# A change to a kernel

A Trainium2 kernel in raw Bass. Each change is traced through the code before it is run; then its result is given, and at the end why.

## The inputs

From the reference program:

~~~python
kernel_name = 'mk_conv_attn_hybrid_d2_conv_nchw384_bd3b13'
~~~

The reference program's inputs, by name, type and shape:

~~~text
x: float32 [8, 384, 32, 32]
L0_conv_norm_w: float32 [384]
L0_conv_in_proj_w: float32 [768, 384]
L0_conv_conv1d_w: float32 [384, 4]
L0_conv_conv1d_b: float32 [384]
L0_conv_x_proj_w: float32 [56, 384]
L0_conv_dt_proj_w: float32 [384, 24]
L0_conv_dt_proj_b: float32 [384]
L0_conv_A_log: float32 [384, 16]
L0_conv_D_param: float32 [384]
L0_conv_out_proj_w: float32 [384, 384]
L0_conv_scale_mod: float32 [1]
L0_conv_dw_w: float32 [384, 3, 3]
L0_conv_dw_b: float32 [384]
L0_conv_res_scale: float32 [1]
L1_attn_Wq: float32 [384, 384]
L1_attn_bq: float32 [384]
L1_attn_Wk: float32 [384, 384]
L1_attn_bk: float32 [384]
L1_attn_Wv: float32 [384, 384]
L1_attn_bv: float32 [384]
L1_attn_Wo: float32 [384, 384]
L1_attn_bo: float32 [384]
L1_ffn_c_fc_1: float32 [1536, 32]
L1_ffn_c_fc_2: float32 [1, 12]
L1_ffn_c_proj_1: float32 [32, 1536]
L1_ffn_c_proj_2: float32 [12, 1]
~~~

## The kernel

This version passes the check below. Parts that the changes do not touch are left out, as marked.

~~~python
from contextlib import ExitStack
import concourse.bass as bass
from concourse import mybir
F32 = mybir.dt.float32
BF16 = mybir.dt.bfloat16
ALU = mybir.AluOpType
ACT = mybir.ActivationFunctionType
AX = mybir.AxisListType.X
NB, C, HH, WW = 8, 384, 32, 32
L = HH * WW
KT = C // 128
HALF = L // 2
NS = 16
NTAP = 4
RANK = 24
NH, DH = 6, 64
QT = L // 128
FF = 1536
NF = FF // 128
KI = 32
WP = WW + 2
UP = L + 2 * (NTAP - 1)
ROWS = 2 * NS * KT
DROWS = NS * KT
VK = KT - 1
NG2 = 2 * NS
NHB = 5
YIN = 16 * 2 * NS
LAG = 2
# ... lines 30 to 41 stand in the diff
ITEMS = (
# ... lines 43 to 54 stand in the diff
def slots():
    total = sum(w for _, _, w in ITEMS)
    out, at = [[] for _ in range(ROWS)], 0.0
    for kind, n, w in ITEMS:
        out[min(ROWS - 1, int(at * ROWS / total))].append((kind, n))
        at += w
# ... lines 61 to 67 stand in the diff
    return [(kind, n) for kind, n in SLOTS[r] if kind in STEP or layer1 and (more or kind not in NEXT)]
def hybrid_block(nc, x, chan, scal, k128, k32, w_in, w_x, w_dt, w_out, wq, wk, wv, wo, fc1, fc2, pr1, pr2, kept, bc_rows, out):
    with ExitStack() as ctx:
        def sb(name, shape, dt=F32):
            return ctx.enter_context(nc.sbuf_tensor(name, shape, dt))
        def sem(name):
            return ctx.enter_context(nc.semaphore(name))
        vec = sb("vec", [128, KT, NV])
        consts = sb("consts", [128, 256])
        ident, ones_c = consts[:, 0:128], consts[:, 128:256]
        ident_bf = sb("ident_bf", [128, 128], BF16)
        causal_bf = sb("causal_bf", [128, 128], BF16)
# ... lines 80 to 82 left out
        w_qp, w_ko, v_w = (sb(n, [128, KT, C]) for n in ("w_qp", "w_ko", "v_w"))
        q_w, op_w = w_qp, w_qp
        k_w, o_w = w_ko, w_ko
        fc_bf = sb("fc_bf", [128, FF], BF16)
        mixed = sb("mixed", [128, C])
        dt_w = [mixed[32:32 + RANK, 0:C], mixed[96:96 + RANK, 0:C]]
        kout_w = mixed[64:64 + KI, 0:C]
# ... lines 90 to 96 stand in the diff
        uc_b = sb("uc_b", [128, KT, L])
        y = sb("y", [128, KT, L])
        zs = sb("zs", [128, KT, L])
        hb = [sb(f"hb{i}", [128, L]) for i in range(NHB)]
        b_row = [sb(f"b_row{i}", [128, L]) for i in range(2)]
        c_row = [sb(f"c_row{i}", [128, L]) for i in range(2)]
        narrow = sb("narrow", [128, L])
# ... lines 104 to 106 left out
        early = du_f[:, 0, 0:256]
        xa = sb("xa", [128, KT, L])
        xn_area = sb("xn_area", [128, KT * L])
        area0 = sb("area0", [128, KT * HH * WP + KT * 2 * WP])
        area1 = sb("area1", [128, KT * UP])
        area2 = sb("area2", [128, KT * L])
        prob = sb("prob", [128, L])
        pt = sb("pt", [128, L])
        xr_a, xr_b, xr_rest = pt[:, 0:HALF].bitcast(BF16), pt[:, HALF:L].bitcast(BF16), prob
        def tiled(area):
            return area[:, 0:KT * L].rearrange("p (k t) -> p k t", k=KT)
        ip_w = xn_area[:, 0:KT * 2 * C].rearrange("p (k e) -> p k e", k=KT)
        xnp = area0[:, :].rearrange("p (k h w) -> p k h w", k=KT, h=HH + 2)
        up = area1[:, :].rearrange("p (k t) -> p k t", k=KT)
        uc_f = tiled(area2)
        xnext, xsq, rstd = tiled(area2), tiled(area1), prob
        gate = du_f
        soft = [[hb[0], hb[1], hb[2]], [tiled(area1)[:, k, :] for k in range(KT)]]
        uc = [uc_f, uc_b]
        du = [du_f, uc_b]
# ... lines 127 to 135 stand in the diff
        bc_raw = [pt[64 * d:64 * d + 32, :] for d in range(2)]
        pS = pW[:, 0:2, :].rearrange("p b t -> p (b t)")
        pT = pW[:, 2:4, :].rearrange("p b t -> p (b t)")
        dt_bank = [pBC[0], pBC[1], pS, pT, pS, pT]
        consts_in, prep_act, prep_dve, prep_pe, prep_pool, fc_split = (
            sem(n) for n in ("consts_in", "prep_act", "prep_dve", "prep_pe", "prep_pool", "fc_split"))
        x_in, xn_in, win_in, out_dma, kept_out, kept_in = (
            sem(n) for n in ("x_in", "xn_in", "win_in", "out_dma", "kept_out", "kept_in"))
# ... lines 144 to 150 left out
        dt_ready, relu_done, sp_abs, sp_exp, sp_ready, delta_ready, du_ready = (
            sem(n) for n in ("dt_ready", "relu_done", "sp_abs", "sp_exp", "sp_ready", "delta_ready", "du_ready"))
        da_ready, m1_done, scan_done, m2_done = (
            sem(n) for n in ("da_ready", "m1_done", "scan_done", "m2_done"))
        y_in = [sem(f"y_in{k}") for k in range(KT)]
        bc_out = [sem(f"bc_out{d}") for d in range(2)]
        b_in = [sem(f"b_in{i}") for i in range(2)]
        c_in = [sem(f"c_in{i}") for i in range(2)]
        q_in, k_in, op_in, o_in = (sem(n) for n in ("q_in", "k_in", "op_in", "o_in"))
# ... lines 160 to 169 stand in the diff
        def at(per, b, n):
            v = b * per + n
# ... lines 172 to 181 stand in the diff
            iteration(0, True, False, True)
            with eng.Fori(1, NB - 1) as b:
                iteration(b, True, True, True)
            iteration(NB - 1, True, True, False)
            iteration(NB, False, True, False)
        def rows():
# ... lines 188 to 192 left out
        def _(sp):
# ... lines 194 to 197 left out
            for dst, src in ((vec[:, :, :], chan.rearrange("(k p) v -> p k v", p=128)),
                             (consts[:, :], k128[:, 0:256]), (early[:, :], k128[:, 256:512]),
                             (small[0:1, 0:2], scal[:, :]),
                             (prob[0:KI, 0:2 * C], k32[:, :]),
                             (small[0:12, 2:3], fc2[:, :]),
                             (small[0:12, 3:4], pr2[:, :]),
                             (xp_w[:, :, :], w_x.rearrange("(k p) e -> p k e", p=128)),
                             (dt_w[0], w_dt[:, :]), (dt_w[1], w_dt[:, :]),
# ... lines 206 to 217 stand in the diff
            def load_rows(b, g):
                d, n, s = g // NS, g % NS, g % 2
                sp.wait_ge(m1_done, at(ROWS, b, KT * (g - 1)))
                if g in (0, NS):
                    sp.wait_ge(bc_out[d], at(16, b, 16))
                sp.dma_start(b_row[s][:, :], bc_rows[d, n:n + 1, :].broadcast_to([128, L])).then_inc(b_in[s], 16)
                sp.wait_ge(m2_done, at(ROWS, b, KT * (g - 1)))
                sp.dma_start(c_row[s][:, :], bc_rows[d, NS + n:NS + n + 1, :].broadcast_to([128, L]))\
# ... lines 226 to 244 stand in the diff
                elif (kind, n) == ("mlp_out", 1):
                    sp.wait_ge(x2_ready, at(2, a, 2))
                    sp.dma_start(out[a].rearrange("(k p) t -> p k t", p=128), xa[:, :, :]).then_inc(out_dma, 16)
            def iteration(b, layer0, layer1, more):
                if layer0:
                    sp.wait_ge(xa_ready, at(6, b, 0))
                    sp.dma_start(xres[:, :, :], x[b].rearrange("(k p) t -> p k t", p=128)).then_inc(x_in, 16)
                    store_rows(b, 0)
                    load_rows(b, 0)
                    load_rows(b, 1)
                    sp.wait_ge(xres_ready, at(3, b, 3))
                    sp.dma_start(kept.rearrange("(k p) t -> p k t", p=128), xres[:, :, :]).then_inc(kept_out, 16)
# ... lines 257 to 262 stand in the diff
                            load_rows(b, g)
                        for r in range(KT * (g - 2), KT * (g - 1)):
                            for kind, n in beside(r, layer1, more):
                                beside_rows(kind, n, b, more)
                    sp.wait_ge(da_ready, at(ROWS, b, ROWS))
                    sp.wait_ge(kept_out, at(16, b, 16))
                    sp.dma_start(xres[:, :, :], kept.rearrange("(k p) t -> p k t", p=128)).then_inc(kept_in, 16)
# ... lines 270 to 276 left out
            sp.wait_ge(out_dma, 16 * NB)
            sp.wait_ge(win_in, 16 * (NB - 1))
            sp.wait_ge(xn_in, 16 * NB)
            sp.wait_ge(x_in, 16 * NB)
            sp.wait_ge(kept_out, 16 * NB)
            sp.wait_ge(kept_in, 16 * NB)
            sp.wait_ge(q_in, 16 * NB)
# ... lines 284 to 290 stand in the diff
            rep = prob[0:12, C:2 * C]
            for k in range(KT):
                pe.matmul(pW[:, 0, k:k + 1], rep[:, 128 * k:128 * k + 128], small[0:12, 2:3], start=True, stop=True)
# ... lines 294 to 300 stand in the diff
                    mm = pe.matmul(bank, w[:, k, cols], src[:, k, toks], start=(k == 0), stop=(k == KT - 1))
                mm.then_inc(done, 1)
            def in_project(b, part):
                if part == 0:
                    pe.wait_ge(xn_ready, at(3, b, 3))
                    pe.wait_ge(rstd_ready, at(1, b, 1))
                    pe.wait_ge(win_in, 16 if isinstance(b, int) else at(16, b, 0))
                else:
                    pe.wait_ge(xa_ready, at(6, b, 0))
                for t in range(6 * part, 6 * part + 6):
# ... lines 311 to 315 left out
                    for k in range(KT):
                        mm = pe.matmul(pW[:, t % 4, :], ip_w[:, k, 128 * m:128 * m + 128],
# ... lines 318 to 320 left out
            def average(bank, src, toks, done):
                for k in range(KT):
                    mm = pe.matmul(bank, ones_c, src[:, k, toks], start=(k == 0), stop=(k == KT - 1))
                mm.then_inc(done, 1)
            def step_size(b, d, k):
                g = KT * d + k
                pe.wait_ge(xd_evac, at(4, b, (1, 1, 2, 4, 4, 4)[g]))
                if g < 2:
                    pe.wait_ge(m2_done, at(ROWS, b, 0))
                if g >= 4:
                    pe.wait_ge(relu_done, at(6, b, g - 1))
                    pe.wait_ge(sp_abs, at(6, b, g - 1))
                for c in range(2):
# ... lines 334 to 369 stand in the diff
                    step_size(b, 1, n)
                elif kind == "ln_mean":
                    for c in range(2):
                        if n == 0:
                            pe.wait_ge(xa_ready, at(6, a, 6))
                            pe.wait_ge(relu_done, at(6, latest(b), 6))
                            pe.wait_ge(sp_abs, at(6, latest(b), 6))
# ... lines 377 to 379 left out
                elif kind == "ln_var":
                    for c in range(2):
                        pe.wait_ge(ln_sq, at(4, a, 2 * n + c + 1))
                        average(pW[:, 2 * c + 1, :], sq_of[n],
                                slice(c * HALF, (c + 1) * HALF), ln_var)
                elif kind == "proj":
                    if n == 0:
                        pe.wait_ge(q_in, at(16, a, 16))
                    elif n == 6:
# ... lines 389 to 397 stand in the diff
                                slice(c * HALF, (c + 1) * HALF), pj_ready)
                    else:
                        j = n - 12
                        for k in range(KT):
# ... lines 402 to 443 stand in the diff
                            slice(c * HALF, (c + 1) * HALF), wo_ready)
                elif kind == "mlp_in":
                    pe.wait_ge(ln_xn, at(2, a, 2))
                    pe.wait_ge(ln_xp, at(2, a, 2))
                    for c in range(2):
                        for k in range(KT):
                            mm = pe.matmul(pW[:, c, :], kin_w[:, k, :],
                                           xn2[:, k, c * HALF:(c + 1) * HALF], start=(k == 0), stop=(k == KT - 1))
                        mm.then_inc(xr_ready, 1)
                elif kind == "mlp":
# ... lines 454 to 456 left out
                    def hidden():
# ... lines 458 to 462 left out
                        for f in range(FGRP):
# ... lines 464 to 466 left out
                            mm = pe.matmul(pW[:, f, :], fc_bf[0:2 * KI, 128 * ft:128 * ft + 128],
# ... lines 468 to 471 left out
                    if q >= 1:
# ... lines 473 to 475 left out
                        for f in range(FGRP):
                            ft = FGRP * (q - 1) + f
                            mm = pe.matmul(pW[0:KI, 3, :], pr_w[:, ft, :], hid[:, (g - 1) % 2, f, :],
                                           start=(ft == 0), stop=(ft == NF - 1))
                        mm.then_inc(r_done, 1)
                elif kind == "mlp_out":
                    pe.wait_ge(r_evac, at(2, a, n + 1))
                    for m in range(KT):
                        mm = pe.matmul(pW[:, m, :], kout_w[:, 128 * m:128 * m + 128],
# ... lines 485 to 492 left out
            def iteration(b, layer0, layer1, more):
                if layer0:
# ... lines 495 to 499 left out
                    for d in range(2):
                        pe.wait_ge(uc_ready, at(6, b, 3 * d + 3))
                        for c in range(2):
                            for k in range(KT):
                                mm = pe.matmul(pW[0:56, 2 * d + c, :], xp_w[:, k, :],
# ... lines 505 to 533 left out
        def _(act):
# ... lines 535 to 567 left out
            def tap(b, j):
# ... lines 569 to 576 left out
                dst = gate[:, VK, :] if j == 0 else hb[j % 2][:, :]
                act.activation(dst.rearrange("p (h w) -> p h w", w=WW), win, ACT.Identity,
                               bias=vec[:, VK, V_DWB:V_DWB + 1] if j == 0 else 0.0,
# ... lines 580 to 589 left out
            def item(kind, n, b, early):
# ... lines 591 to 593 left out
                elif kind == "step_in" and not early:
# ... lines 595 to 597 left out
                    act.activation(delta[1][:, n, :], dt_bank[KT + n][:, :], ACT.Relu,
                                   bias=vec[:, n, V_DTB:V_DTB + 1]).then_inc(relu_done, 1)
# ... lines 600 to 609 left out
                elif kind == "ln_scale" and early:
# ... lines 611 to 613 left out
                    for c in range(2):
                        act.wait_ge(ln_var, at(4, a, 2 * n + c + 1))
                        act.activation(prob[:, c * HALF:(c + 1) * HALF], pW[:, 2 * c + 1, :], ACT.Ln,
                                       bias=eps5).then_inc(ln_log, 1)
                    for c in range(2):
                        act.wait_ge(ln_log, at(4, a, 2 * n + c + 1))
                        act.activation(prob[:, c * HALF:(c + 1) * HALF], prob[:, c * HALF:(c + 1) * HALF], ACT.Exp,
                                       scale=-0.5).then_inc(ln_rs, 1)
# ... lines 622 to 628 stand in the diff
                        if n >= 6:
                            act.wait_ge(delta_ready, at(6, latest(b), 6))
                        if n < 6:
                            ev = act.activation(qT[:, m, toks], bank, ACT.Identity, bias=bq_s[:, m:m + 1], scale=0.125)
# ... lines 633 to 671 stand in the diff
                    g = c * NFG + q
                    if q < NFG:
                        act.wait_ge(fc_ready, at(2 * NFG, a, g + 1))
                        if g >= 2:
                            act.wait_ge(r_done, at(2 * NFG, a, g - 1))
                        act.activation(hid[:, g % 2, :, :], pW[:, 0:FGRP, :], ACT.Gelu).then_inc(h_ready, 1)
                    else:
                        act.wait_ge(r_done, at(2 * NFG, a, g))
                        act.copy(rr[:, c * HALF:(c + 1) * HALF], pW[0:KI, 3, :]).then_inc(r_evac, 1)
                elif kind == "next_square" and early:
                    act.wait_ge(xn_in, at(16, b + 1, 16))
                    act.wait_ge(xr_ready, at(2, b, 0))
                    act.wait_ge(cv_step, at(24, b + 1, 0))
                    for k in range(KT):
# ... lines 686 to 692 stand in the diff
            def iteration(b, layer0, layer1, more):
                if layer0:
                    if isinstance(b, int) and b == 0:
# ... lines 696 to 705 left out
                    for d in range(2):
                        for k in range(KT):
                            act.wait_ge(cv_step, at(24, b, 12 * d + 9 + k + 1))
                            act.activation(uc[d][:, k, :], uc[d][:, k, :], ACT.Silu,
                                           bias=vec[:, k, V_CB:V_CB + 1]).then_inc(uc_ready, 1)
# ... lines 711 to 742 left out
        def _(dve):
# ... lines 744 to 757 left out
            dve.tensor_scalar(vec[:, :, V_A:V_A + NS], vec[:, :, V_A:V_A + NS], -1.0, None, ALU.mult)
            dve.tensor_scalar(bq_s, vec[:, :, V_BQ], 0.125, None, ALU.mult)
            dve.wait_ge(prep_pe, 1)
            for k in range(KT):
                dve.tensor_scalar(kin_w[:, k, :].rearrange("p (q i) -> p q i", q=4),
# ... lines 763 to 768 stand in the diff
            dve.tensor_tensor(g_col, small[:, 8:9], small[:, 9:10], ALU.mult).then_inc(prep_dve, 1)
            dve.wait_ge(prep_dve, 2)
            def relu(b, k):
                dve.wait_ge(sp_abs, at(6, b, k + 1))
                dve.wait_ge(da_ready, at(ROWS, b, 0))
                dve.tensor_scalar(delta[0][:, k, :], dt_bank[k][:, :], vec[:, k, V_DTB:V_DTB + 1], 0.0,
                                  ALU.add, ALU.max).then_inc(relu_done, 1)
# ... lines 776 to 835 left out
            def scan_row(b, r, n, k, d):
# ... lines 837 to 839 left out
                dve.tensor_tensor_scan(flow(d, buf), flow(d, buf), flow(d, hb[r % NHB][:, :]), 0.0,
                                       ALU.mult, ALU.add).then_inc(scan_done, 1)
            def output_row(b, r, n, k, d):
                g = NS * d + n
                if k == 0:
                    dve.wait_ge(c_in[g % 2], at(16 * NS, b, 16 * (g // 2 + 1)))
# ... lines 846 to 851 stand in the diff
                    soft_sum(b, 1, n)
                    times_u(b, 1, n)
                elif kind == "ln_mean" and not early:
                    for c in range(2):
                        toks = slice(c * HALF, (c + 1) * HALF)
                        if n == 0:
                            dve.wait_ge(ip_ready, at(12, latest(b), 12))
                        dve.wait_ge(ln_mean, at(4, a, 2 * n + c + 1))
                        dve.tensor_tensor(lnx_of[n][:, :, toks], xa[:, :, toks],
                                          pW[:, 2 * c:2 * c + 1, :].broadcast_to([128, KT, HALF]),
                                          ALU.subtract).then_inc(ln_xc, 1)
                elif kind == "ln_scale" and not early:
                    toks = slice(0, HALF)
                    dve.wait_ge(ln_rs, at(4, a, 2 * n + 1))
# ... lines 866 to 892 stand in the diff
                    dve.wait_ge(wo_ready, at(6, a, n + 1))
                    dve.scalar_tensor_tensor(out=xa[:, m, toks], in0=pW[:, n % 4, :], scalar=vec[:, m, V_BO:V_BO + 1],
                                             in1=xa[:, m, toks], op0=ALU.add, op1=ALU.add).then_inc(wo_add, 1)
                elif kind == "mlp_in" and not early:
                    dve.wait_ge(xr_step, at(5, a, 1))
                    dve.tensor_tensor(xr_rest[:, :], pS, xr_a, ALU.subtract).then_inc(xr_step, 1)
# ... lines 899 to 965 left out
                        item(kind, i, b, False)
            samples(dve, iteration)
        @block.gpsimd
# ... lines 969 to 978 stand in the diff
                                       prob[:, toks].unsqueeze(1).broadcast_to([128, KT, HALF]), ALU.mult)\
                        .then_inc(ln_xp, 1)
            def input_row(b, r, n, k, d):
# ... lines 982 to 1040 left out
def kernel(**inputs):
# ... lines 1042 to 1045 left out
    at = {n[8:]: np.asarray(v) for n, v in inputs.items() if n.startswith("L1_attn_")}
# ... lines 1047 to 1067 left out
    for name, a in arrays.items():
        a = np.ascontiguousarray(a)
        feed[f"in_{name}"] = a
        args.append(nc.dram_tensor(f"in_{name}", a.shape, mybir.dt.from_np(a.dtype), kind="ExternalInput").ap())
# ... lines 1072 to 1077 left out
~~~

## The check

Each version is built for the chip and then run in the instruction-level simulator with its race detector on. The run must end, and the outputs must be finite and agree with the reference within bounds. A version can fail by a data race, a semaphore race, a deadlock, NaN or inf, wrong values, a read of memory that it has not written, or a refusal by the build. The simulator fills memory that was never written with NaN and refuses most reads of bytes that still belong to an earlier tile. The race detector takes semaphore waits and drains, with what follows from them, as order. Queue order serves between TensorE's matmuls and transposes, except in the row-tile case below; on another engine it does not order a compute instruction's write after an earlier compute instruction's read, whatever the distance. It also counts as data races, when nothing orders them, two engines on one PSUM bank and 32-partition quadrant, reads included; two matmuls from different row tiles of one tiling mode into one bank and quadrant; and two Pool instructions in which different Q7 cores both read or both write the same 16 partitions, the cores being counted from each operand's start partition. A wait on an engine's compute instruction covers its earlier compute instructions. Most reads of SBUF or PSUM bytes last written under another tensor's name are refused, padding included.

## Change 1, to the kernel above

~~~diff
--- before.py
+++ after.py
@@ -30,12 +30,41 @@
 (V_NW, V_CB, V_DTB, V_D, V_DWB, V_BQ, V_BK, V_BV, V_BO) = range(9)
 V_CW, V_DW, V_A = 9, 13, 22
 NV = V_A + NS
-GROUPS = []
-for _h in range(0, NH, 2):
-    for _g in (_h, _h + 1):
-        GROUPS += [[(_g, QT - 1, 0)]] + [[(_g, i, 0), (_g, QT - 2 - i, 128 * (i + 1))] for i in range(QT // 2 - 1)]
-    GROUPS.append([(_h, QT // 2 - 1, 0), (_h + 1, QT // 2 - 1, HALF)])
-NG = len(GROUPS)
+SFILL = [
+    [(3, 0, 512)], [(1, 0, 256), (5, 512, 256)], [(2, 0, 256), (6, 512, 256)],
+    [(0, 0, 128), (2, 256, 128), (4, 512, 128), (6, 768, 128)],
+    [(4, 0, 512)], [(5, 0, 512)], [(6, 0, 512)], [(7, 0, 512)], [(7, 512, 512)],
+]
+SLOT = [(12, 1), (4, 17), (8, 17), (0, 9), (16, 1), (20, 1), (24, 1), (28, 1), (29, 1)]
+TFILL = [
+    [(0, 0, 512)], [(1, 128, 384), (3, 384, 128)], [(0, 512, 512)], [(2, 256, 256), (6, 768, 256)],
+    [(1, 512, 512)], [(2, 512, 512)], [(3, 512, 512)], [(4, 512, 512)], [(5, 640, 384), (7, 896, 128)],
+]
+NQ = len(SFILL)
+NF9 = NH * NQ
+AHEAD, BEHIND, NPB = NQ + 1, 2, 3
+STEPS = [[("S", 2 * i), ("S", 2 * i + 1)] for i in range(AHEAD // 2)]
+STEPS[-1].append(("M", 0))
+for _g in range(NF9):
+    _step = [("T", _g)]
+    if _g + AHEAD < NF9:
+        _step.append(("S", _g + AHEAD))
+    if _g % NQ == NQ - 1 and _g + 1 < NF9:
+        _step.append(("M", _g // NQ + 1))
+    if _g >= BEHIND:
+        _step.append(("V", _g - BEHIND))
+    STEPS.append(_step)
+STEPS.append([("V", _g) for _g in range(NF9 - BEHIND, NF9)])
+NSTEP = len(STEPS)
+VW = 3 * DH * KT
+LEAD = AHEAD // 2
+TILES = [op for step in STEPS for op in step if op[0] != "V"]
+TILE_AT = {op: t for t, op in enumerate(TILES)}
+DONE_AT = {}
+for _s, _step in enumerate(STEPS):
+    for _kind, _g in _step:
+        if _kind == "V" and _g % NQ in (3, NQ - 1):
+            DONE_AT.setdefault(min(_s + 1, NSTEP - 1), []).append((_g // NQ, int(_g % NQ == NQ - 1), _g))
 NPJ = 20
 FGRP = 3
 NFG = NF // FGRP
@@ -43,12 +72,12 @@
     [("step_bc", 0, 0.5)] + [("step_in", k, 0.5) for k in range(KT)]
     + [("step_log", 0, 1.0)] + [("step_sum", k, 0.4) for k in range(KT)]
     + [("ln_mean", 0, 0.8), ("ln_var", 0, 0.9), ("ln_scale", 0, 0.765)]
-    + [("proj", t, (0.75, 0.75, 0.75, 0.75)[t // 6]) for t in range(NPJ)]
-    + [x for p in range(NG + 1) for x in (("scores", p, 0.9), ("values", p, 0.9))]
-    + [("ctx_t", g, 0.4) for g in range(6)]
+    + [("proj", t, 0.75) for t in range(12)]
+    + [x for i in range(4) for x in (("proj", 12 + 2 * i, 0.6), ("proj", 13 + 2 * i, 0.6), ("att", i, 0.6))]
+    + [("att", i, 0.6 if i < LEAD else 0.95) for i in range(4, NSTEP)]
     + [("wo", t, 0.75) for t in range(6)]
     + [("ln_mean", 1, 0.8), ("ln_var", 1, 0.9), ("ln_scale", 1, 0.9), ("mlp_in", 0, 1.395)]
-    + [x for c in range(2) for x in [("mlp", c * (NFG + 1) + q, 1.6 if q < NFG else 1.6) for q in range(NFG + 1)]
+    + [x for c in range(2) for x in [("mlp", c * (NFG + 1) + q, 1.3) for q in range(NFG + 1)]
        + [("mlp_out", c, 0.7)]]
     + [("next_square", 0, 0.8), ("next_mean", 0, 1.0), ("next_norm", 0, 1.0)]
 )
@@ -61,7 +90,6 @@
     return out
 SLOTS = slots()
 NEXT = ("next_square", "next_mean", "next_norm")
-CROWDED = [n for n in range(1, NG + 1) if any({("values", n - 1), ("scores", n)} <= set(row) for row in SLOTS)]
 STEP = ("step_bc", "step_in", "step_log", "step_sum")
 ALONE = [(kind, n) for kind, n, _ in ITEMS if kind not in NEXT + STEP]
 def beside(r, layer1, more):
@@ -90,7 +118,10 @@
         pr_w = sb("pr_w", [128, NF, KI])
         kin_w = sb("kin_w", [128, KT, 4 * KI])
         small = sb("small", [128, 64])
-        stat = sb("stat", [128, 3, 4])
+        peak = sb("peak", [128, 2, QT, 4])
+        nm, nm_rest = (sb(n, [128, QT]) for n in ("nm", "nm_rest"))
+        nm_parts = sb("nm_parts", [128, QT, 3], BF16)
+        one_bf = sb("one_bf", [4, 1], BF16)
         xres = sb("xres", [128, KT, L])
         delta = [sb("delta", [128, KT, L]), xres]
         du_f = sb("du_f", [128, KT, L])
@@ -127,9 +158,17 @@
         xn1, xn2 = tiled(xn_area), tiled(area1)
         sq_of = [tiled(area0), tiled(area2)]
         lnx_of = [xn1, xn2]
-        qT, kT, ctxT = tiled(area0), tiled(area1), tiled(area0)
-        vtok = area2[:, :].rearrange("p (j c) -> p j c", j=QT)
-        ctxk = xn_area[:, :].rearrange("p (j c) -> p j c", j=QT)
+        qT, kT, ctxT = tiled(area0), tiled(area1), tiled(xn_area)
+        w_spare = w_qp[:, :, :].rearrange("p k c -> p (k c)")
+        vpair = [area2[:, VW * j:VW * j + VW] for j in range(5)]            + [w_spare[:, VW * j:VW * j + VW] for j in range(2)] + [narrow[:, 0:VW]]
+        v_ones = [t.rearrange("p (j m c) -> p j m c", m=KT, c=3 * DH)[:, :, :, DH:2 * DH]
+                  for t in (area2[:, 0:5 * VW], w_spare, narrow[:, 0:VW])]
+        shift = [area0[:, KT * L:KT * L + HALF // 2].bitcast(BF16), narrow[:, VW:VW + HALF // 2].bitcast(BF16)]
+        expT = [prob[:, 0:HALF], prob[:, HALF:L], pt[:, 0:HALF]]
+        rinv = [pt[DH * i:DH * i + DH, HALF:L] for i in range(2)]
+        def values_of(h, j):
+            v0 = 3 * DH * (h // 2) + DH * (h % 2)
+            return vpair[j][:, v0:v0 + 2 * DH]
         hid = area0[:, 0:2 * FGRP * HALF].rearrange("p (s f t) -> p s f t", s=2, f=FGRP)
         pBC = [ctx.enter_context(nc.psum_tensor(f"pBC{i}", [128, L], F32)) for i in range(2)]
         pW = ctx.enter_context(nc.psum_tensor("pW", [128, 4, HALF], F32))
@@ -160,10 +199,11 @@
         yz_ready, op_ready, xa_ready = (sem(n) for n in ("yz_ready", "op_ready", "xa_ready"))
         ln_mean, ln_xc, ln_sq, ln_var, ln_log, ln_rs, ln_xn, ln_xp = (
             sem(n) for n in ("ln_mean", "ln_xc", "ln_sq", "ln_var", "ln_log", "ln_rs", "ln_xn", "ln_xp"))
-        pj_ready, pj_evac, s_ready, nmax_ready, p_ready, tr_ready, pt_ready, pv_done, rinv_ready, ctx_ready = (
-            sem(n) for n in ("pj_ready", "pj_evac", "s_ready", "nmax_ready", "p_ready", "tr_ready", "pt_ready",
-                             "pv_done", "rinv_ready", "ctx_ready"))
-        ct_ready, ct_evac, wo_ready, wo_add = (sem(n) for n in ("ct_ready", "ct_evac", "wo_ready", "wo_add"))
+        pj_ready, pj_evac, s_ready, s_read, nm_step, m_ready, m_evac, t_ready, exp_ready, pv_done = (
+            sem(n) for n in ("pj_ready", "pj_evac", "s_ready", "s_read", "nm_step", "m_ready", "m_evac", "t_ready",
+                             "exp_ready", "pv_done"))
+        rinv_ready, ctx_ready, wo_ready, wo_add, v_one = (
+            sem(n) for n in ("rinv_ready", "ctx_ready", "wo_ready", "wo_add", "v_one"))
         xr_ready, xr_step, fc_ready, h_ready, r_done, r_evac, fo_ready, x2_ready = (
             sem(n) for n in ("xr_ready", "xr_step", "fc_ready", "h_ready", "r_done", "r_evac", "fo_ready",
                              "x2_ready"))
@@ -172,10 +212,14 @@
             return max(v, 0) if isinstance(v, int) else v
         def alone(b):
             return isinstance(b, int) and b == NB
-        def scores_bank(b, n):
-            return pBC[0] if alone(b) and n % 2 else pS
-        def prob_bank(b, half):
-            return pBC[1][:, half * HALF:(half + 1) * HALF] if alone(b) else pW[:, 2 + half, :]
+        def tile_banks(b):
+            rows = [pW[:, 0, :], pW[:, 1, :]]
+            return rows + [t[:, c * HALF:(c + 1) * HALF] for t in pBC for c in range(2)] if alone(b) else rows
+        def tile_bank(b, op):
+            banks = tile_banks(b)
+            return banks[TILE_AT[op] % len(banks)]
+        def proj_bank(n):
+            return pW[:, n % 4 if n < 12 else 2 + n % 2, :]
         def latest(b):
             return min(b, NB - 1) if isinstance(b, int) else b
         def samples(eng, iteration):
@@ -206,12 +250,12 @@
                              (v_w[:, :, :], wv.rearrange("(k p) e -> p k e", p=128)),
                              (fc_raw[0:KI, :], fc1[:, :]), (fc_raw[KI:2 * KI, :], fc1[:, :]),
                              (fc_raw[2 * KI:3 * KI, :], fc1[:, :]), (fc_raw[3 * KI:4 * KI, :], fc1[:, :]),
-                             (pr_w[:, :, :], pr1.rearrange("(f p) i -> p f i", p=128))):
+                             (pr_w[:, :, :], pr1.rearrange("(f p) i -> p f i", p=128)),
+                             (o_w[:, :, :], wo.rearrange("(k p) e -> p k e", p=128))):
                 sp.dma_start(dst, src).then_inc(consts_in, 16)
             def load_weight(dst, src, landed):
                 sp.dma_start(dst[:, :, :], src.rearrange("(k p) e -> p k e", p=128)).then_inc(landed, 16)
             load_weight(op_w, w_out, op_in)
-            load_weight(k_w, wk, k_in)
             def store_rows(b, d):
                 sp.wait_ge(xd_evac, at(4, b, 2 * d + 2))
                 sp.dma_start(bc_rows[d], bc_raw[d]).then_inc(bc_out[d], 16)
@@ -226,19 +270,17 @@
                   .then_inc(c_in[s], 16)
             def beside_rows(kind, n, b, more):
                 a = b - 1
-                if (kind, n) == ("proj", 5):
-                    sp.wait_ge(pj_ready, at(NPJ, a, 6))
-                    if not alone(b):
-                        load_weight(op_w, w_out, op_in)
-                elif (kind, n) == ("proj", 11):
+                if (kind, n) == ("proj", 11):
                     sp.wait_ge(pj_ready, at(NPJ, a, 12))
                     load_weight(o_w, wo, o_in)
-                elif (kind, n) == ("ctx_t", 5) and more:
-                    sp.wait_ge(ct_evac, at(6, a, 6))
-                    sp.dma_start(ip_w, w_in.rearrange("(k p) e -> p k e", p=128)).then_inc(win_in, 16)
+                elif (kind, n) == ("wo", 0) and not alone(b):
+                    sp.wait_ge(pv_done, at(NF9, a, NF9))
+                    load_weight(op_w, w_out, op_in)
                 elif (kind, n) == ("wo", 5) and not alone(b):
                     sp.wait_ge(wo_ready, at(6, a, 6))
                     load_weight(k_w, wk, k_in)
+                    if more:
+                        sp.dma_start(ip_w, w_in.rearrange("(k p) e -> p k e", p=128)).then_inc(win_in, 16)
                 elif (kind, n) == ("ln_var", 1) and more:
                     sp.wait_ge(ln_var, at(4, a, 4))
                     load_next(b + 1)
@@ -257,6 +299,8 @@
                     if more and not layer1:
                         sp.wait_ge(du_ready, at(6, b, 3))
                         load_next(b + 1)
+                        sp.wait_ge(prep_pe, 1)
+                        load_weight(k_w, wk, k_in)
                     store_rows(b, 1)
                     for g in range(2, NG2 + 2):
                         if g < NG2:
@@ -284,7 +328,7 @@
             sp.wait_ge(k_in, 16 * NB)
             sp.wait_ge(op_in, 16 * NB)
             sp.wait_ge(o_in, 16 * NB)
-        NCONST = 16 * 16
+        NCONST = 16 * 17
         @block.tensor
         def _(pe):
             pe.wait_ge(consts_in, NCONST)
@@ -294,7 +338,12 @@
             pe.matmul(pW[0:KI, 1, 0:C], small[0:12, 3:4].broadcast_to([12, KI]), rep, start=True, stop=True)
             pe.wait_ge(prep_pool, 1)
             pe.matmul(pW[:, 2, 0:2], small[0:1, 32:33].broadcast_to([1, 128]), small[0:1, 0:2],
-                      start=True, stop=True).then_inc(prep_pe, 1)
+                      start=True, stop=True)
+            for m in range(KT):
+                for k in range(KT):
+                    mm = pe.matmul(pW[:, 3, m:m + 1], o_w[:, k, 128 * m:128 * m + 128], vec[:, k, V_BV:V_BV + 1],
+                                   start=(k == 0), stop=(k == KT - 1))
+            mm.then_inc(prep_pe, 1)
             pe.wait_ge(prep_dve, 1)
             def project(bank, w, cols, src, toks, done):
                 for k in range(KT):
@@ -334,36 +383,71 @@
                     mm = pe.matmul(dt_bank[g][:, c * HALF:(c + 1) * HALF], dt_w[d][:, 128 * k:128 * k + 128],
                                    dtr[d][:, c * HALF:(c + 1) * HALF], start=True, stop=True)
                 mm.then_inc(dt_ready, 1)
+            def bank_free(b, op):
+                a, t = b - 1, TILE_AT[op] - len(tile_banks(b))
+                if t < 0:
+                    pe.wait_ge(pj_evac, at(NPJ, a, 12))
+                    if alone(b):
+                        pe.wait_ge(m2_done, at(ROWS, a, ROWS))
+                else:
+                    kind, n = TILES[t]
+                    if kind == "S":
+                        pe.wait_ge(s_read, at(NF9, a, n + 1))
+                    elif kind == "M":
+                        pe.wait_ge(m_evac, at(NH, a, n + 1))
+                    else:
+                        pe.wait_ge(exp_ready, at(NF9, a, n + 1))
             def scores(b, n):
-                a, bank = b - 1, scores_bank(b, n)
-                pe.wait_ge(pj_evac, at(NPJ, a, NPJ))
-                if alone(b):
-                    pe.wait_ge(m2_done, at(ROWS, a, ROWS))
-                    if n >= 2:
-                        pe.wait_ge(p_ready, at(NG, a, n - 1))
-                elif n:
-                    pe.wait_ge(p_ready, at(NG, a, n))
-                for h, i, c0 in GROUPS[n]:
-                    p0, end = DH * (h % 2), c0 + 128 * (i + 1)
-                    q = qT[p0:p0 + DH, h // 2, 128 * i:128 * i + 128]
-                    for lo, hi in ((c0, min(end, HALF)), (max(c0, HALF), end)):
-                        if lo < hi:
-                            pe.matmul(bank[:, lo:hi], q, kT[p0:p0 + DH, h // 2, lo - c0:hi - c0],
-                                      start=True, stop=hi != end)
-                    mm = pe.matmul(bank[:, end - 128:end], ident_bf[:, :], causal_bf[:, :], start=False, stop=True)
+                h, bank, at0 = n // NQ, tile_bank(b, ("S", n)), 0
+                p0 = DH * (h % 2)
+                bank_free(b, ("S", n))
+                for i, k0, w in SFILL[n % NQ]:
+                    diagonal = k0 + w == 128 * (i + 1)
+                    mm = pe.matmul(bank[:, at0:at0 + w], qT[p0:p0 + DH, h // 2, 128 * i:128 * i + 128],
+                                   kT[p0:p0 + DH, h // 2, k0:k0 + w], start=True, stop=not diagonal)
+                    at0 += w
+                    if diagonal:
+                        mm = pe.matmul(bank[:, at0 - 128:at0], ident_bf[:, :], causal_bf[:, :], start=False, stop=True)
                 mm.then_inc(s_ready, 1)
-            def transpose_prob(b, g):
-                a = b - 1
-                pe.wait_ge(p_ready, at(NG, a, g + 1))
-                for half in range(2):
-                    if g:
-                        pe.wait_ge(pt_ready, at(2 * NG, a, 2 * g - 1 + half))
-                    if g and half and not alone(b):
-                        pe.wait_ge(ctx_ready, at(NG, a, g))
-                    for j in range(4):
-                        mm = pe.transpose(prob_bank(b, half)[:, 128 * j:128 * j + 128],
-                                          prob[:, half * HALF + 128 * j:half * HALF + 128 * j + 128], ident)
-                    mm.then_inc(tr_ready, 1)
+            def maxima(b, h):
+                bank = tile_bank(b, ("M", h))
+                bank_free(b, ("M", h))
+                pe.wait_ge(nm_step, at(5 * NH, b - 1, 5 * h + 5))
+                for i in range(QT):
+                    c, j = i // 4, i % 4
+                    mm = pe.matmul(bank[32 * c:32 * c + 3, 128 * j:128 * j + 128], nm_parts[:, i, :], ident_bf[:, :],
+                                   start=True, stop=True)
+                mm.then_inc(m_ready, 1)
+            def scores_t(b, g):
+                h, bank, at0 = g // NQ, tile_bank(b, ("T", g)), 0
+                p0 = DH * (h % 2)
+                bank_free(b, ("T", g))
+                pe.wait_ge(m_evac, at(NH, b - 1, h + 1))
+                for j, t0, w in TFILL[g % NQ]:
+                    c, diagonal, out_t = t0 // HALF, t0 == 128 * j, bank[:, at0:at0 + w]
+                    pe.matmul(out_t, kT[p0:p0 + DH, h // 2, 128 * j:128 * j + 128],
+                              qT[p0:p0 + DH, h // 2, t0:t0 + w], start=True, stop=False)
+                    if diagonal:
+                        pe.matmul(out_t[:, 0:128], causal_bf[:, :], ident_bf[:, :], start=False, stop=False)
+                    mm = pe.matmul(out_t, one_bf[0:3, :].broadcast_to([3, 128]),
+                                   shift[c][0:3, t0 - c * HALF:t0 - c * HALF + w], start=False, stop=True)
+                    at0 += w
+                mm.then_inc(t_ready, 1)
+            def values(b, g):
+                a, h, q, at0 = b - 1, g // NQ, g % NQ, 0
+                pe.wait_ge(exp_ready, at(NF9, a, g + 1))
+                if g == 0:
+                    pe.wait_ge(pj_evac, at(NPJ, a, NPJ))
+                    pe.wait_ge(v_one, at(1, a, 1))
+                if h and q in (0, 2):
+                    pe.wait_ge(ctx_ready, at(2 * NH, a, 2 * h - 1 + q // 2))
+                for j, t0, w in TFILL[q]:
+                    c = t0 // HALF
+                    last = (q, j) in ((3, 2), (NQ - 1, 7))
+                    mm = pe.matmul(pW[:, 2 + c, t0 - c * HALF:t0 - c * HALF + w], values_of(h, j),
+                                   expT[g % NPB][:, at0:at0 + w], start=(j == 0), stop=last)
+                    at0 += w
+                mm.then_inc(pv_done, 1)
             def item(kind, n, b):
                 a = b - 1
                 if kind == "step_in":
@@ -389,9 +473,11 @@
                         pe.wait_ge(k_in, at(16, a, 16))
                     pe.wait_ge(ln_xn, at(2, a, 1))
                     pe.wait_ge(ln_xp, at(2, a, 1))
-                    if n >= 4:
+                    if n >= 12:
+                        pe.wait_ge(pj_evac, at(NPJ, a, n - 1))
+                    elif n >= 4:
                         pe.wait_ge(pj_evac, at(NPJ, a, n - 3))
-                    bank = pW[:, n % 4, :]
+                    bank = proj_bank(n)
                     if n < 12:
                         m, c = n % 6 // 2, n % 2
                         project(bank, (q_w, k_w)[n // 6], slice(128 * m, 128 * m + 128), xn1,
@@ -402,42 +488,21 @@
                             mm = pe.matmul(bank[:, 0:C], xn1[:, k, 128 * j:128 * j + 128], v_w[:, k, :],
                                            start=(k == 0), stop=(k == KT - 1))
                         mm.then_inc(pj_ready, 1)
-                elif kind == "scores" and alone(b):
-                    if n:
-                        transpose_prob(b, n - 1)
-                    for m in ((0, 1) if n == 0 else (n + 1,)):
-                        if m < NG:
-                            scores(b, m)
-                elif kind == "scores":
-                    if n < NG:
-                        scores(b, n)
-                    if n:
-                        transpose_prob(b, n - 1)
-                elif kind == "values":
-                    if n:
-                        g = n - 1
-                        pe.wait_ge(pt_ready, at(2 * NG, a, 2 * g + 2))
-                        if alone(b):
-                            pe.wait_ge(ctx_ready, at(NG, a, g))
-                        for t, (h, i, c0) in enumerate(GROUPS[g]):
-                            for j in range(i + 1):
-                                mm = pe.matmul(pW[:, 3, DH * t:DH * t + DH], pt[:, c0 + 128 * j:c0 + 128 * j + 128],
-                                               vtok[:, j, DH * h:DH * h + DH], start=(j == 0), stop=(j == i))
-                        mm.then_inc(pv_done, 1)
-                elif kind == "ctx_t":
-                    m, c = n // 2, n % 2
-                    pe.wait_ge(ctx_ready, at(NG, a, NG))
-                    if n >= 4:
-                        pe.wait_ge(ct_evac, at(6, a, n - 3))
-                    for j in range(4):
-                        mm = pe.transpose(pW[:, n % 4, 128 * j:128 * j + 128],
-                                          ctxk[:, 4 * c + j, 128 * m:128 * m + 128], ident)
-                    mm.then_inc(ct_ready, 1)
+                elif kind == "att":
+                    for what, i in STEPS[n]:
+                        if what == "S":
+                            scores(b, i)
+                        elif what == "M":
+                            maxima(b, i)
+                        elif what == "T":
+                            scores_t(b, i)
+                        else:
+                            values(b, i)
                 elif kind == "wo":
                     m, c = n // 2, n % 2
                     if n == 0:
                         pe.wait_ge(o_in, at(16, a, 16))
-                    pe.wait_ge(ct_evac, at(6, a, 6))
+                    pe.wait_ge(ctx_ready, at(2 * NH, a, 2 * NH))
                     if n >= 4:
                         pe.wait_ge(wo_add, at(6, a, n - 3))
                     project(pW[:, n % 4, :], o_w, slice(128 * m, 128 * m + 128), ctxT,
@@ -622,7 +687,7 @@
                 elif kind == "proj" and not early:
                     act.wait_ge(pj_ready, at(NPJ, a, n + 1))
                     act.wait_ge(ln_var, at(4, a, 2))
-                    bank = pW[:, n % 4, :]
+                    bank = proj_bank(n)
                     if n < 12:
                         m, c = n % 6 // 2, n % 2
                         toks = slice(c * HALF, (c + 1) * HALF)
@@ -633,39 +698,29 @@
                         else:
                             ev = act.activation(kT[:, m, toks], bank, ACT.Identity, bias=vec[:, m, V_BK:V_BK + 1])
                     else:
-                        ev = act.copy(vtok[:, n - 12, :], bank[:, 0:C])
+                        heads = vpair[n - 12].rearrange("p (m c) -> p m c", m=KT)
+                        act.copy(heads[:, :, 0:DH], bank[:, 0:C].rearrange("p (m c) -> p m c", m=KT)[:, :, 0:DH])
+                        ev = act.copy(heads[:, :, 2 * DH:3 * DH],
+                                      bank[:, 0:C].rearrange("p (m c) -> p m c", m=KT)[:, :, DH:2 * DH])
                     ev.then_inc(pj_evac, 1)
-                elif kind == "values" and early:
-                    if n:
-                        g = n - 1
-                        for half in range(2):
-                            act.wait_ge(tr_ready, at(2 * NG, a, 2 * g + half + 1))
-                            if g:
-                                act.wait_ge(pv_done, at(NG, a, g))
-                            act.copy(pt[:, half * HALF:(half + 1) * HALF], prob_bank(b, half)).then_inc(pt_ready, 1)
-                    if n < NG:
-                        act.wait_ge(nmax_ready, at(NG, a, n + 1))
-                        if n:
-                            act.wait_ge(tr_ready, at(2 * NG, a, 2 * n))
-                        else:
-                            act.wait_ge(ln_xn, at(2, a, 1))
-                            act.wait_ge(ln_xp, at(2, a, 1))
-                        if n >= 2:
-                            act.wait_ge(ctx_ready, at(NG, a, n - 1))
-                        for t, (h, i, c0) in enumerate(GROUPS[n]):
-                            st = 2 * (n % 2) + t
-                            end = c0 + 128 * (i + 1)
-                            ex = act.activation(prob[:, c0:end], scores_bank(b, n)[:, c0:end], ACT.Exp, bias=stat[:, 0, st:st + 1],
-                                                accum_out=stat[:, 1, st:st + 1])
-                        ex.then_inc(p_ready, 1)
-                elif kind == "ctx_t" and not early:
-                    m, c = n // 2, n % 2
-                    act.wait_ge(ct_ready, at(6, a, n + 1))
-                    act.activation(ctxT[:, m, c * HALF:(c + 1) * HALF], pW[:, n % 4, :], ACT.Identity,
-                                   bias=vec[:, m, V_BV:V_BV + 1]).then_inc(ct_evac, 1)
+                elif kind == "att" and not early:
+                    for what, i in STEPS[n]:
+                        if what == "M":
+                            act.wait_ge(m_ready, at(NH, a, i + 1))
+                            act.copy(shift[0][0:3, :], tile_bank(b, ("M", i))[0:3, :])
+                            act.copy(shift[1][0:3, :], tile_bank(b, ("M", i))[32:35, :]).then_inc(m_evac, 1)
+                        elif what == "T":
+                            act.wait_ge(t_ready, at(NF9, a, i + 1))
+                            if i == 0:
+                                act.wait_ge(ln_xn, at(2, a, 1))
+                                act.wait_ge(ln_xp, at(2, a, 1))
+                            if i >= NPB:
+                                act.wait_ge(pv_done, at(NF9, a, i - NPB + 1))
+                            act.activation(expT[i % NPB], tile_bank(b, ("T", i)), ACT.Exp).then_inc(exp_ready, 1)
                 elif kind == "mlp_in" and not early:
                     act.wait_ge(xr_ready, at(2, a, 2))
-                    act.wait_ge(pv_done, at(NG, a, NG))
+                    act.wait_ge(pv_done, at(NF9, a, NF9))
+                    act.wait_ge(ctx_ready, at(2 * NH, a, 2 * NH))
                     act.copy(xr_a, pS).then_inc(xr_step, 1)
                 elif kind == "mlp" and not early:
                     c, q = n // (NFG + 1), n % (NFG + 1)
@@ -686,7 +741,7 @@
                         act.activation(xsq[:, k, :], xnext[:, k, :], ACT.Square).then_inc(sq_ready, 1)
                 elif kind == "next_mean" and not early:
                     act.wait_ge(ms_ready, at(2, b + 1, 2))
-                    act.wait_ge(tr_ready, at(2 * NG, b, 0))
+                    act.wait_ge(pv_done, at(NF9, b, 0))
                     act.activation(rstd[:, :], pS, ACT.Ln, bias=eps6).then_inc(ms_log, 1)
                     act.wait_ge(ms_log, at(1, b + 1, 1))
                     act.activation(rstd[:, :], rstd[:, :], ACT.Exp, scale=-0.5).then_inc(rstd_ready, 1)
@@ -763,6 +818,7 @@
                                   early[:, 160 + KI * k:192 + KI * k].unsqueeze(1).broadcast_to([128, 4, KI]),
                                   pW[:, 0, k:k + 1], None, ALU.mult)
             dve.tensor_tensor(kout_w, prob[0:KI, 0:C], pW[0:KI, 1, 0:C], ALU.mult)
+            dve.tensor_tensor(vec[:, :, V_BO], vec[:, :, V_BO], pW[:, 3, 0:KT], ALU.add)
             dve.tensor_copy(small[:, 8:10], pW[:, 2, 0:2]).then_inc(prep_dve, 1)
             dve.wait_ge(prep_dve, 1)
             dve.tensor_copy(rs_col, small[:, 9:10])
@@ -846,6 +902,35 @@
                 dve.wait_ge(scan_done, at(ROWS, b, r + 1))
                 dve.tensor_tensor(hb[r % NHB][:, :], pBC[r % 2][:, :], c_row[g % 2][:, :], ALU.mult)\
                    .then_inc(m2_done, 1)
+            def row_max(b, n):
+                (s0, ds), w = SLOT[n % NQ], SFILL[n % NQ][0][2]
+                np_ = HALF // w
+                dve.wait_ge(s_ready, at(NF9, b - 1, n + 1))
+                dst = peak[:, n // NQ % 2, :, :].rearrange("p i s -> p (i s)")[:, s0:s0 + ds * (np_ - 1) + 1:ds]
+                dve.tensor_reduce(dst, tile_bank(b, ("S", n)).rearrange("p (a w) -> p a w", w=w), AX, ALU.max,
+                                  negate=True).then_inc(s_read, 1)
+            def split_max(b, h):
+                a = b - 1
+                dve.wait_ge(s_read, at(NF9, a, NQ * (h + 1)))
+                dve.tensor_reduce(nm[:, :], peak[:, h % 2, :, :], AX, ALU.min).then_inc(nm_step, 1)
+                dve.wait_ge(nm_step, at(5 * NH, a, 5 * h + 1))
+                if h:
+                    dve.wait_ge(m_ready, at(NH, a, h))
+                dve.tensor_copy(nm_parts[:, :, 0], nm[:, :]).then_inc(nm_step, 1)
+                dve.wait_ge(nm_step, at(5 * NH, a, 5 * h + 2))
+                dve.tensor_tensor(nm_rest[:, :], nm[:, :], nm_parts[:, :, 0], ALU.subtract).then_inc(nm_step, 1)
+                dve.wait_ge(nm_step, at(5 * NH, a, 5 * h + 3))
+                dve.tensor_copy(nm_parts[:, :, 1], nm_rest[:, :]).then_inc(nm_step, 1)
+                dve.wait_ge(nm_step, at(5 * NH, a, 5 * h + 4))
+                dve.tensor_tensor(nm_parts[:, :, 2], nm_rest[:, :], nm_parts[:, :, 1], ALU.subtract)\
+                   .then_inc(nm_step, 1)
+            def normalise(b, h, c, g):
+                a, p0 = b - 1, DH * (h % 2)
+                dve.wait_ge(pv_done, at(NF9, a, g + 1))
+                dve.reciprocal(rinv[h % 2], pW[DH - p0:2 * DH - p0, 2 + c, :]).then_inc(rinv_ready, 1)
+                dve.wait_ge(rinv_ready, at(2 * NH, a, 2 * h + c + 1))
+                dve.tensor_tensor(ctxT[p0:p0 + DH, h // 2, c * HALF:(c + 1) * HALF], pW[p0:p0 + DH, 2 + c, :], rinv[h % 2],
+                                  ALU.mult).then_inc(ctx_ready, 1)
             def item(kind, n, b, early):
                 a = b - 1
                 if kind == "step_sum" and not early:
@@ -866,27 +951,16 @@
                     dve.tensor_tensor(lnx_of[n][:, :, toks], lnx_of[n][:, :, toks],
                                       prob[:, toks].unsqueeze(1).broadcast_to([128, KT, HALF]), ALU.mult)\
                        .then_inc(ln_xn, 1)
-                elif kind == "values" and early and n < NG:
-                    dve.wait_ge(s_ready, at(NG, a, n + 1))
-                    if n >= 2:
-                        dve.wait_ge(p_ready, at(NG, a, n - 1))
-                    for t, (h, i, c0) in enumerate(GROUPS[n]):
-                        st = 2 * (n % 2) + t
-                        mx = dve.tensor_reduce(stat[:, 0, st:st + 1], scores_bank(b, n)[:, c0:c0 + 128 * (i + 1)], AX, ALU.max,
-                                               negate=True)
-                    mx.then_inc(nmax_ready, 1)
-                elif (kind == "scores" and early == (n not in CROWDED) and n >= 2
-                      or kind == "values" and not early and n == NG):
-                    g = n - 2 if kind == "scores" else n - 1
-                    st, nt = 2 * (g % 2), len(GROUPS[g])
-                    dve.wait_ge(p_ready, at(NG, a, g + 1))
-                    dve.reciprocal(stat[:, 2, st:st + nt], stat[:, 1, st:st + nt]).then_inc(rinv_ready, 1)
-                    dve.wait_ge(rinv_ready, at(NG, a, g + 1))
-                    dve.wait_ge(pv_done, at(NG, a, g + 1))
-                    for t, (h, i, c0) in enumerate(GROUPS[g]):
-                        cx = dve.tensor_scalar(ctxk[:, i, DH * h:DH * h + DH], pW[:, 3, DH * t:DH * t + DH],
-                                               stat[:, 2, st + t:st + t + 1], None, ALU.mult)
-                    cx.then_inc(ctx_ready, 1)
+                elif kind == "att" and early:
+                    for what, i in STEPS[n]:
+                        if what == "S":
+                            row_max(b, i)
+                elif kind == "att":
+                    for what, i in STEPS[n]:
+                        if what == "S" and i % NQ == NQ - 1:
+                            split_max(b, i // NQ)
+                    for h, c, g in DONE_AT.get(n, ()):
+                        normalise(b, h, c, g)
                 elif kind == "wo" and not early:
                     m, c = n // 2, n % 2
                     toks = slice(c * HALF, (c + 1) * HALF)
@@ -969,10 +1043,17 @@
         def _(pool):
             pool.memset(small[0:1, 32:33], 1.0).then_inc(prep_pool, 1)
             pool.memset(narrow[:, :], 0.0).then_inc(prep_pool, 1)
-            pool.memset(stat[:, :, :], 0.0).then_inc(prep_pool, 1)
+            pool.memset(peak[:, :, :, :], 3.0e38)
+            pool.memset(one_bf[:, :], 1.0).then_inc(prep_pool, 1)
             def item(kind, n, b):
                 a = b - 1
-                if kind == "ln_scale":
+                if kind == "proj" and n == 8:
+                    pool.wait_ge(pj_ready, at(NPJ, a, 6))
+                    pool.wait_ge(relu_done, at(6, latest(b), 6))
+                    for t in v_ones:
+                        ms = pool.memset(t, 1.0)
+                    ms.then_inc(v_one, 1)
+                elif kind == "ln_scale":
                     toks = slice(HALF, L)
                     pool.wait_ge(ln_rs, at(4, a, 2 * n + 2))
                     pool.tensor_tensor(lnx_of[n][:, :, toks], lnx_of[n][:, :, toks],
~~~

### Trace

1. Hunks in order.
- Tables: `GROUPS` becomes `SFILL`, `TFILL`, `SLOT`, `STEPS`; NF9 = 54, NSTEP = 5+54+1 = 60, VW = 576.
- `ITEMS`: `att` replaces `scores`, `values`, `ctx_t`; `CROWDED` goes.
- SBUF: `peak`, `nm`, `nm_rest`, `nm_parts`, `one_bf` replace `stat`.
- Views: `ctxT` in `xn_area`; `vpair`, `v_ones` in `area2`, `w_qp`, `narrow`; `shift`; `expT` in `prob`/`pt`; `rinv` in `pt[:, 512:1024]`.
- Semaphores: 15 replace 14.
- `tile_bank` (pW banks 0, 1; six banks when alone), `proj_bank`.
- SP: `o_w` among the constants, NCONST 272; the loads of `k_w`, `op_w`, `ip_w` move.
- PE: bias fold into bank 3; `bank_free`, `scores`, `maxima`, `scores_t`, `values`; `wo` waits on `ctx_ready`.
- ACT: V evacuation, `shift` copies, Exp; new waits in `mlp_in`, `next_mean`.
- DVE: `V_BO` add, `row_max`, `split_max`, `normalise`.
- Pool: memsets of `peak`, `one_bf`, `v_ones`.

2. SP counts. The constant list had 16 entries and has 17, so 16·17 matches. `k_in` gets one load at b=0 plus b=1..7, which is 8. `op_in` is 1+7. `o_in` keeps 8 from `("proj", 11)`. The first `k_w` load overwrites `o_w` behind `sp.wait_ge(prep_pe, 1)`, which now sits on the last fold matmul. `op_w` overwrites `w_spare` behind `pv_done` = 54. `ip_w` overwrites `ctxT` behind `wo_ready` = 6. All of these close.

3. Tables. `SLOT` indices are 4·tile+slot: q=1 gives 4, 21; q=2 gives 8, 25; q=3 gives 0, 9, 18, 27; the others give 12, 16, 20, 24, 28, 29. Tile 6 gets keys 0:512, 512:768, 768:896, with the diagonal on the last piece. Unused slots hold 3e38 and lose the `min` of negated maxima. In `TFILL`, half 0 gets key blocks 0, 1, 3, 2 and half 1 gets 0, 6, 1, 2, 3, 4, 5, 7. Every fill is 512 columns.

4. PSUM flags. The Trainium skill, PSUM — Partial Sum Buffer, states that a start clears the bits of the whole bank. In `scores` and `scores_t` each piece finishes accumulating before the next start. In `values`, `start=(j == 0)` falls at q=0 (bank 2) and q=2 (bank 3), each writing all 512 columns. No open group is cleared.

5. Row tiles. `scores_t` mixes K=64 (row 0 or 64), K=128 and K=3 in one bank. These appear to be three tiling modes, whereas the rule names row tiles of one mode; the Trainium skill does not say how K=3 is classed. Heads of opposite parity in one bank are separated by `bank_free`, which waits on the reader of tile t−2 (t−6 when alone), and that reader waited on the producer.

6. Bank reuse. Proj 12 (bank 2) waits `pj_evac` ≥ 11, which covers n=10. Proj 13 waits 12, which covers n=11. The first S tiles wait 12. V(0) waits 20 and `v_one`. V(h,0) waits `ctx_ready` 2h−1, the read of bank 2 by head h−1; V(h,2) waits 2h. `wo` waits 12, which follows the last Exp through `pv_done`. Each bank has one reading engine at a time.

7. Deadlock through crowded rows? The weights total 101.41, so a row is 1.056 units. `att` 4 starts at 22.865, giving row 21; `att` 5 starts at 23.465, giving row 22. So M(0), which needs the late `split_max` of step 4, does not sit behind an early `row_max` of step 5. Later, `split_max(h+1)` runs at step 9h+12 and M(h+1) at 9h+13, after that step's S. V(h,2) at 9h+9 needs `normalise(h-1,1)` at 9h+7. The row loops are left out; no cycle appears in the printed lines.

8. Small buffers. The M(h+1) copies into `shift` wait `m_ready`, and T(h,8) precedes M(h+1) on PE, so that wait covers it. `shift[0]` ends at 3328 ≤ 3468 and `shift[1]` at 832 ≤ 1024. `expT` reuse waits `pv_done` i−2. `peak`, `nm` and `nm_rest` rewrites follow DVE's own `nm_step` waits. `nm_parts` waits `m_ready` ≥ h. The other users of `narrow`, the `xnp` padding and the ordering of the `bc_raw` store against `expT[2]` lie in lines left out.

9. `rinv`. Layout first: an even head has [V, ones], so the sums are on partitions 64:128, matching `pW[DH - p0:2 * DH - p0]`; an odd head mirrors this. Both halves of a head use `rinv[h % 2]`. `normalise(h,0)` ends with `tensor_tensor(..., rinv[h % 2], ALU.mult).then_inc(ctx_ready, 1)`, reaching 2h+1. `normalise(h,1)` then writes `dve.reciprocal(rinv[h % 2], ...)` after only `dve.wait_ge(pv_done, g + 1)`. Is that write ordered after the read? DVE queue order does not count for a write after a read.
- PE waits for `ctx_ready` ≥ 2h+1 only at V(h+1,0), which comes after V(h,8).
- h ≤ 4: the read is at step 9h+11. At step 9h+12 `row_max` of S(9h+17) follows, and `split_max` waits `s_read` ≥ 9(h+2), which covers earlier DVE work. For h=4 that tile is S53, the last one. The write is at 9h+16. Closed.
- h=5: the read is at step 56 (g=48) and the write at step 59 (g=53). S tiles end at step 48, so `att` 57 and 58 issue nothing on DVE. `values` waited `ctx_ready` only up to 10, and the read raises it to 11.
- For b ≤ 7, three weights of 0.95 span about 2.7 rows, so `output_row` with `dve.wait_ge(scan_done, ...)` on a later scan falls between them and closes the pair.
- For `iteration(NB, False, True, False)`, layer0 is false, so there are no scan rows. DVE goes from the `tensor_tensor` to `wait_ge(pv_done, 54)` and then the `reciprocal`. `pv_done` 54 depends on `exp_ready`, `t_ready`, `m_evac` and `ctx_ready` ≤ 10, none of which follows the read. The `rinv_ready` wait comes after the write. The removed block kept the reciprocals in alternating `stat` slots, with `ctx_ready` waits on ACT, and nothing replaces that here. The loop over `ALONE` is left out apart from `item(kind, i, b, False)`. On the printed lines, the write of `pt[64:128, 512:1024]` is unordered against the read.

10. Remaining places. Pool's `v_ones` memsets start at partition 0, wait `pj_ready` ≥ 6 (the q weights are consumed) and `relu_done`, and touch columns that ACT's V copies do not. `normalise` takes one PSUM input. The fold of `bv` through `o_w` is exact because the probabilities sum to 1. SBUF grows by under 1 KiB.

11. Weighing. The missing order in step 9 does not depend on timing; it arises in the last iteration, for head 5. A deadlock, a refused operand or a stale read in the omitted lines would come earlier, but none follows from the printed lines. Wrong values would only be judged after the run. The forecast is a data race on `rinv[1]` on DVE.

Verdict before the run: it fails with a data race (chance of passing: 14 in 100).

### Result

The version failed with a data race.

~~~text
RaceCondition: Single-core race (core 0)
WRITE(pt) without proper synchronization with prior op READ(pt) which is DVE instruction #3193, but this WRITE is only synchronized with DVE instructions through #3192.
Prior Instruction I-10925 : DVE TensorTensor wait:S[rinv_ready]>=95 out=[dt.float32@xn_area_set+198656:[[3072, 64], [1, 512]]] in=[dt.float32@pW_set+132096:[[2048, 64], [1, 512]], dt.float32@pt_set+66048:[[1024, 64], [1, 512]]] op=AluOpType.mult  update:S[ctx_ready]++1
Current Instruction I-10927 : DVE Reciprocal wait:S[pv_done]>=432 out=[dt.float32@pt_set+66048:[[1024, 64], [1, 512]]] in=[dt.float32@pW_set+1536:[[2048, 64], [1, 512]]]  update:S[rinv_ready]++1
~~~

## Trying a fix

Step 9 found it. `rinv_ready` 95 is 12·7+11: head 5, half 0, multiplying by `rinv[1]`; `pv_done` 432 is 54·8, before half 1's `reciprocal` into the same bytes. The repair must order that write after the multiply; a `ctx_ready` wait in `normalise` serves every head.

~~~diff
--- before.py
+++ after.py
@@ -928,4 +928,5 @@
                 a, p0 = b - 1, DH * (h % 2)
                 dve.wait_ge(pv_done, at(NF9, a, g + 1))
+                dve.wait_ge(ctx_ready, at(2 * NH, a, 2 * h + c))
                 dve.reciprocal(rinv[h % 2], pW[DH - p0:2 * DH - p0, 2 + c, :]).then_inc(rinv_ready, 1)
                 dve.wait_ge(rinv_ready, at(2 * NH, a, 2 * h + c + 1))
~~~

Before half c of head h, `ctx_ready` has been raised exactly 2h+c times in this sample, all by earlier DVE multiplies, so the wait can be met and orders the rewrite after the last read of `rinv`. No space or count changes. The race showed only at the end of the last sample's attention, so earlier order probably holds. The remaining risk is in the tail after it and in wrong values, such as the reuse of `narrow`. Chance of passing: 80 in 100.

The patched version passed the check.

The patched version passed, which confirms the missing order between the two halves of head 5; it was not run on a chip. The patch cures the fault: the multiply's own increment now precedes the rewrite. At c = 0 the wait adds nothing: for heads 1 to 5 `values` already waits for `ctx_ready` 2h before `pv_done` can reach that count, and for head 0 any earlier sample's `wo` on PE waited for all twelve increments. The change is kept whole, and the printed lines show no second place to mend.

## Why change 1 failed

The deciding rule comes from the check's description: on DVE, queue order does not order a write after an earlier read. Heads 0 to 4 have `split_max`'s `s_read` wait between the two halves. Head 5 of earlier samples is likely covered by DVE's scan-row waits. Before the change, alternating `stat` slots and `ctx_ready` waits protected the reciprocals.

Harm on a chip is unsettled. The Trainium skill, VectorE: DVE Perf Modes, measures stale same-engine reads after writes, which is a different order from this write after a read.

The trace in hindsight. Step 9 decided it and holds: it named the buffer, the head, the peeled last sample and the missing wait.

Left-out lines carried the cover for b ≤ 7 and the `ALONE` loop in step 9, step 7's row loops and step 8's doubts over `narrow`, the `xnp` padding and the `bc_raw` store; step 5 guessed the tiling modes. The message arose only in the last sample, which fits that cover. The patched version differs by one wait, so those doubts are cleared for the check, not for the chip.

To carry over. Where a change reuses a scratch buffer on one engine other than TensorE, find for each rewrite a semaphore wait or drain that orders it after the previous read. The wait may be on that read's own increment, on a later compute instruction of the same engine, or on another engine's increment that itself follows the read. Run this for the last head and the peeled final iteration, where interleaved work that supplied an incidental wait is absent.
